# A change to a kernel

A Trainium2 kernel in raw Bass. Each change is traced through the code before it is run; then its result is given, and at the end why.

## The inputs

From the reference program:

~~~python
kernel_name = 'mk_adaln_d1_jaxref_r4_e501ff'
_drawn_inputs = setup_inputs
def setup_inputs(seed: int=0):
    np.random.seed(seed)
    _w = jnp.asarray
    def _L0_attn_setup():
        import jax, jax.numpy as jnp
        import numpy as np
        N_HEAD = 16
        key = jax.random.key(seed)
        k1, k2, k3 = jax.random.split(key, 3)
        B, T, C = (4, 512, 512)
        x = jax.random.normal(k1, (B, T, C), dtype=jnp.float32)
        W_attn = jax.random.normal(k2, (3 * C, C), dtype=jnp.float32) * 0.02
        W_proj = jax.random.normal(k3, (C, C), dtype=jnp.float32) * 0.02
        return {'x': x, 'W_attn': W_attn, 'W_proj': W_proj}
    _L0_attn_in = _L0_attn_setup()
    def _L0_ffn_setup():
        import jax, jax.numpy as jnp
        import numpy as np
        B, P = (32, 64)
        DIMS = [512, 1024, 1024, 512]
        key = jax.random.key(seed)
        ks = jax.random.split(key, 7)
        def lin(k, fan_out, fan_in):
            s = 1.0 / np.sqrt(fan_in)
            return jax.random.uniform(k, (fan_out, fan_in), jnp.float32, -s, s)
        return {'classifier_input': jax.random.normal(ks[0], (B, P, DIMS[0]), jnp.float32), 'W1': lin(ks[1], DIMS[1], DIMS[0]), 'b1': jax.random.uniform(ks[2], (DIMS[1],), jnp.float32, -0.02, 0.02), 'W2': lin(ks[3], DIMS[2], DIMS[1]), 'b2': jax.random.uniform(ks[4], (DIMS[2],), jnp.float32, -0.02, 0.02), 'W3': lin(ks[5], DIMS[3], DIMS[2]), 'b3': jax.random.uniform(ks[6], (DIMS[3],), jnp.float32, -0.02, 0.02)}
    _L0_ffn_in = _L0_ffn_setup()
    _L0_c = _w((lambda *s: np.random.randn(*s).astype(np.float32) * 0.05)(8, 512))
    _L0_wmod = _w((lambda *s: np.random.randn(*s).astype(np.float32) * 0.05)(512, 6 * 512) * 512 ** (-0.5))
    _d = {'L0_attn_x': _L0_attn_in['x'], 'L0_attn_W_attn': _L0_attn_in['W_attn'], 'L0_attn_W_proj': _L0_attn_in['W_proj'], 'L0_ffn_W1': _L0_ffn_in['W1'], 'L0_ffn_b1': _L0_ffn_in['b1'], 'L0_ffn_W2': _L0_ffn_in['W2'], 'L0_ffn_b2': _L0_ffn_in['b2'], 'L0_ffn_W3': _L0_ffn_in['W3'], 'L0_ffn_b3': _L0_ffn_in['b3'], 'L0_c': _L0_c, 'L0_wmod': _L0_wmod}
    _x0 = _d['L0_attn_x']
    _d['L0_attn_x'] = jax.random.normal(jax.random.fold_in(jax.random.key(seed), 1), (8, 512, 512), dtype=_x0.dtype)
    del _x0
    return _d
def setup_inputs(seed=0):
    import zlib
    import numpy as np
    out = dict(_drawn_inputs(seed))
    spreads = {}
    factors = {'L0_attn_W_attn': 8.0,
     'L0_attn_W_proj': 8.0,
     'L0_ffn_W1': 10.56,
     'L0_ffn_b1': 64.0,
     'L0_ffn_b2': 64.0,
     'L0_ffn_b3': 63.723,
     'L0_ffn_W2': 2.973}
    for name, (base, spread) in spreads.items():
        noise = np.random.default_rng([zlib.crc32(name.encode()), seed]).standard_normal(out[name].shape)
        drawn = base * np.exp(spread * noise) if base else spread * noise
        out[name] = jnp.asarray(drawn.astype(out[name].dtype))
    for name, factor in factors.items():
        out[name] = (out[name] * factor).astype(out[name].dtype)
    return out
~~~

## The kernel

This version passes the check below. Parts that the changes do not touch are left out, as marked.

~~~python
from contextlib import ExitStack
import concourse.bass as bass
from concourse import mybir
F32 = mybir.dt.float32
F32R = mybir.dt.float32r
F16 = mybir.dt.float16
BF16 = mybir.dt.bfloat16
ALU = mybir.AluOpType
ACT = mybir.ActivationFunctionType
AX = mybir.AxisListType
P = 128
B, T, C = 8, 512, 512
H, D = 16, 32
F = 1024
NC_ = C // P
NF = F // P
NT = T // P
PAIRS = H // 2
GROUPS = H // 4
UNITS = 5
SOFTMAX_SCALE = float(D) ** -0.5
P_SHIFT = 12 * 0.6931471805599453
# ... lines 23 to 25 left out
VW = 3 * D + 1
TERMS = ((0, 0), (0, 1), (1, 0))
def f32(ap):
    return ap.bitcast(F32)
def wait_apart(engine, sem, value, held):
    engine.wait_ge(*held)
    engine.wait_ge(sem, value)
class Memory:
    def __init__(self, nc, ctx):
        self.nc, self.ctx = nc, ctx
    def sb(self, name, shape, dt=F32):
        return self.ctx.enter_context(self.nc.sbuf_tensor(name, shape, dt))
    def banks(self, name, n):
        return [self.ctx.enter_context(self.nc.psum_tensor(f"{name}{i}", [P, 512], F32)) for i in range(n)]
    def sem(self, name):
        return self.ctx.enter_context(self.nc.semaphore(name))
def build(nc, x, wqkv_t, wproj_t, w1_t, b1_c, w2_t, b2_c, w3_t, b3, c_t, wmod, attn_dram, gate_dram, out):
    with ExitStack() as ctx:
        mem = Memory(nc, ctx)
        ident = mem.sb("ident", [P, P])
        mod_cols = mem.sb("mod_cols", [P, 2, 2 * NC_, B])
        with ExitStack() as attention_ctx:
            amem = Memory(nc, attention_ctx)
            wqkv = amem.sb("wqkv", [P, 2, NC_, 3 * C], F32R)
# ... lines 50 to 52 left out
            setup(nc, ident, mod_cols, wqkv, mask_qk, mask_kq, ident_bf, wqkv_t, c_t, wmod, gate_dram)
            attention(nc, amem, x, wqkv, ident, mask_qk, mask_kq, ident_bf, mod_cols, attn_dram)
        with ExitStack() as mlp_ctx:
            mmem = Memory(nc, mlp_ctx)
            wproj = mmem.sb("wproj", [P, 2, NC_, C], F32R)
            w1 = mmem.sb("w1", [P, 2, NC_, F], F32R)
            w2 = mmem.sb("w2", [P, 2, NF, F], F32R)
            w3 = mmem.sb("w3", [P, 2, NF, C], F32R)
            weights = ((wproj_t, wproj), (w1_t, w1), (w2_t, w2), (w3_t, w3))
            mlp(nc, mmem, x, attn_dram, gate_dram, weights, b1_c, b2_c, b3, ident, mod_cols, out)
def setup(nc, ident, mod_cols, wqkv, mask_qk, mask_kq, ident_bf, wqkv_t, c_t, wmod, gate_dram):
    SIX = 6 * C
    GATES = (2, 5)
    with ExitStack() as ctx:
        mem = Memory(nc, ctx)
        raw = mem.sb("wqkv_raw", [P, NC_, 3 * C])
# ... lines 69 to 72 left out
        flip = mem.sb("gate_abs", [B, 2, C])
        sign = mem.sb("gate_sign", [B, 2, C])
        gates = mem.sb("gates", [B, 2, C])
        psum = mem.banks("mod_psum", 7)
        c_in, gates_out = mem.sem("c_in"), mem.sem("gates_out")
        raw_in = [mem.sem(f"raw_in{c}") for c in range(NC_)]
        wm_in = [mem.sem(f"wm_in{c}") for c in range(NC_)]
        pool_step, exp_done, silu_step, mod_mm, rows_done = (
            mem.sem(n) for n in ("pool_step", "exp_done", "silu_step", "mod_mm", "rows_done"))
        gate_in, gate_step, col_mm, w_hi, w_lo = (
            mem.sem(n) for n in ("gate_in", "gate_step", "col_mm", "w_hi", "w_lo"))
        with nc.Block() as block:
            @block.sync
            def _(sp):
                sp.dma_start(cc[:], c_t.rearrange("(c p) b -> p c b", p=P)).then_inc(c_in, 16)
                for c in range(NC_):
                    sp.dma_start(raw[:, c, :], wqkv_t[c * P:(c + 1) * P, :]).then_inc(raw_in[c], 16)
                for c in range(NC_):
                    sp.dma_start(wm[:, c, :], wmod[c * P:(c + 1) * P, :]).then_inc(wm_in[c], 16)
                sp.wait_ge(gate_step, 5)
                sp.dma_start(gate_dram.rearrange("b (g n) -> b g n", g=2), gates[:]).then_inc(gates_out, 16)
                sp.wait_ge(gates_out, 16)
            @block.gpsimd
            def _(pool):
                nc.gpsimd.memset(ident[:], 0.0).then_inc(pool_step, 1)
# ... lines 98 to 101 left out
                for m in (ident, ident_bf):
# ... lines 103 to 109 left out
            def _(act):
                act.wait_ge(c_in, 16)
                nc.scalar.activation(silu[:], cc[:], ACT.Exp, scale=-1.0).then_inc(exp_done, 1)
                for c in range(NC_):
                    act.wait_ge(raw_in[c], 16)
                    nc.scalar.copy(wqkv[:, 0, c, :], raw[:, c, :]).then_inc(w_hi, 1)
                for j, plus in ((0, 0.0), (1, 1.0), (3, 0.0), (4, 1.0)):
                    act.wait_ge(mod_mm, j + 1)
                    nc.scalar.activation(rows[:, j * C:(j + 1) * C], psum[j][0:B, :], ACT.Identity, bias=plus)\
                        .then_inc(rows_done, 1)
            @block.vector
            def _(dve):
# ... lines 122 to 126 left out
                nc.vector.tensor_tensor(silu[:], silu[:], cc[:], ALU.mult).then_inc(silu_step, 1)
                for c in range(NC_):
                    dve.wait_ge(w_hi, c + 1)
                    nc.vector.tensor_tensor(wqkv[:, 1, c, :], raw[:, c, :], f32(wqkv[:, 0, c, :]), ALU.subtract)\
                        .then_inc(w_lo, 1)
                for j in GATES:
                    dve.wait_ge(mod_mm, j + 1)
                    nc.vector.tensor_copy(rows[:, j * C:(j + 1) * C], psum[j][0:B, :]).then_inc(gate_in, 1)
                dve.wait_ge(gate_in, 2)
                g = rows[:].rearrange("b (s j n) -> b s j n", s=2, j=3)[:, :, 2, :]
                nc.vector.tensor_scalar(sign[:], g, 0.0, 2.0, ALU.is_ge, ALU.mult).then_inc(gate_step, 1)
                nc.vector.scalar_tensor_tensor(out=flip[:], in0=g, scalar=-1.0, in1=g, op0=ALU.mult, op1=ALU.max)\
# ... lines 139 to 143 left out
                nc.vector.tensor_tensor(gates[:], sign[:], flip[:], ALU.mult).then_inc(gate_step, 1)
# ... lines 145 to 147 left out
            def _(pe):
                pe.wait_ge(silu_step, 3)
                for c in range(NC_):
                    pe.wait_ge(wm_in[c], 16)
                    for j in range(6):
                        mm = nc.tensor.matmul(psum[j][0:B, :], silu[:, c, :], wm[:, c, j * C:(j + 1) * C],
# ... lines 154 to 158 left out
                for s in range(2):
                    for j in range(2):
                        for c in range(NC_):
                            at = ((s * 2 + j) * NC_ + c) * B
                            src = (3 * s + j) * C + c * P
                            mm = nc.tensor.transpose(psum[6][:, at:at + B], rows[:, src:src + P], ident[0:B, 0:B])
                mm.then_inc(col_mm, 1)
BY_QUERY = ((0, 0, 3, 0), (1, 0, 2, 0), (1, 0, 0, 384), (2, 1, 3, 0), (3, 1, 2, 0), (3, 1, 0, 384),
            (4, 0, 1, 0), (4, 1, 1, 256))
BY_KEY = ((0, 0, 0, 0), (1, 0, 3, 0), (1, 0, 1, 128), (2, 1, 0, 0), (3, 1, 3, 0), (3, 1, 1, 128),
# ... lines 169 to 171 left out
def diagonals(bank, u, by_key):
    first = {t: col if by_key else col + P * t for u2, _, t, col in (BY_KEY if by_key else BY_QUERY) if u2 == u}
    if u in (0, 2):
        at = list(first.values())[0]
# ... lines 176 to 179 left out
    at = min(first.values())
# ... lines 181 to 183 left out
TURN, QK, V = "turn", "qk", "v"
def qk(f):
    return [(QK, f, c) for c in range(NC_)]
def values(g, t):
    return [(V, g, t, i) for i in range(2)]
NEXT_FROM = 4
SEQUENCE = [(TURN, c) for c in range(NC_)] + qk(0) + qk(1) + qk(2) + qk(3) + values(0, 0) + values(0, 1) \
# ... lines 191 to 193 left out
SLOT_ORDER = [(NEXT_FROM + i) % PAIRS for i in range(PAIRS)]
WORK = {p: [[] for _ in range(UNITS)] for p in SLOT_ORDER}
for i, p in enumerate(SLOT_ORDER):
    for j in range(PER_SLOT[i]):
        WORK[p][j * UNITS // PER_SLOT[i] if i else min(j, UNITS - 1)].append(SEQUENCE[sum(PER_SLOT[:i]) + j])
assert sum(PER_SLOT) == len(SEQUENCE)
def last_item(item):
    return item[0] == TURN or item[-1] == (NC_ - 1 if item[0] == QK else 1)
def unit_of(item):
    return item if item[0] == TURN else item[:-1]
ORDER = [unit_of(i) for i in SEQUENCE if last_item(i)]
LIN = len(ORDER)
assert LIN % 2 == 0
def attention(nc, mem, x, wqkv, ident, mask_qk, mask_kq, ident_bf, mod_cols, attn_dram):
    xt = mem.sb("x_tiles", [P, NT, C])
    stats = mem.sb("bn_stats", [P, NT, 6])
    mean_var = mem.sb("mean_var", [P, NT, 2])
    var_eps = mem.sb("var_eps", [P, NT])
    rstd = mem.sb("rstd", [P, NT])
    minus_half = mem.sb("minus_half", [P, NT])
    mod_now = mem.sb("mod_now", [P, 2 * NC_])
    full = mem.sb("full", [P, 2, T])
    h = mem.sb("h_parts", [P, 2, NC_, T], F32R)
    qk_parts = mem.sb("qk_parts", [P, 2, 2, 2, T], F32R)
# ... lines 218 to 225 stand in the diff
    o_sum = mem.sb("o_sum", [P, 2, NT, 2, D])
    o_rcp = mem.sb("o_rcp", [P, 2, NT, 2, 1])
    o = mem.sb("o_rows", [P, 2, NT, P])
    score_bank, key_bank, lin_bank = mem.banks("score", 2), mem.banks("key_score", 2), mem.banks("lin", 2)
    o_bank, turn_bank = mem.banks("o_bank", 1)[0], mem.banks("turn", 1)[0]
# ... lines 231 to 241 stand in the diff
                             "consts", "ones_ready"))
    o_out = [mem.sem(f"o_out{g}") for g in range(2)]
    LIN_CREDITS, SCORE_CREDITS, KEY_CREDITS, PV_CREDITS, SCALED_CREDITS, V_CREDITS = 2, 2, 2, 4, 2, 2
    O_CREDITS = 1
    STACK_DMAS = 3 * 4
    V_UNITS = 2 * NT
    def lin_no(n, unit):
        return LIN * n + ORDER.index(unit)
    def lin_bank_of(unit):
# ... lines 251 to 256 stand in the diff
        if p < lag:
            return None if first else (b - 1, p - lag + PAIRS)
        return (b, p - lag) if p - lag < PAIRS else None
    def work(b, p, u, more):
        if p >= PAIRS or (p >= NEXT_FROM and not more):
            return ()
        return [(b + 1 if p >= NEXT_FROM else b, item) for item in WORK[p][u]]
    def before_first():
        return [item for p in range(NEXT_FROM, PAIRS) for step in WORK[p] for item in step]
    TAIL = 4
    def over_batches(engine, slot):
        for p in range(PAIRS):
            slot(0, p, True, True)
        with engine.Fori(1, B - 1) as b:
            for p in range(PAIRS):
                slot(b, p, False, True)
        for p in range(PAIRS + TAIL):
            slot(B - 1, p, False, False)
    with nc.Block() as block:
        @block.sync
        def _(sp):
            def load_x(n):
                for t in range(NT):
                    sp.dma_start(xt[:, t, :], x[n, t * P:(t + 1) * P, :]).then_inc(x_in[t], 16)
            def load_stack(n, g):
                sp.wait_ge(lin_taken, LIN_CREDITS + lin_no(n, (QK, 2 * g + 1)) + 1)
                for block_row, (q_part, k_part) in enumerate(((0, 0), (1, 0), (0, 1))):
                    for j in range(4):
                        src = f32(qk_parts[32 * j:32 * j + 32, g % 2, :, :, :]).rearrange("p s l n -> p (s l) n")
                        step = 2 + k_part - q_part
                        sp.dma_start(f32(stack[32 * block_row:32 * block_row + 32, :, 4 * g + j, :]),
                                     src[:, q_part:q_part + step + 1:step, :]).then_inc(stack_in[g], 16)
            def after_item(n, item):
                if item[0] == QK and item[1] % 2 and last_item(item):
                    load_stack(n, item[1] // 2)
            for g in range(2):
                sp.sem_inc(o_out[g], 16)
            load_x(0)
            for item in before_first():
                after_item(0, item)
            def slot(b, p, first, more):
                if p == 0 and more:
                    wait_apart(sp, lin_done, lin_no(b, (TURN, NC_ - 1)) + 1, (o_out[0], 16))
                    load_x(b + 1)
# ... lines 301 to 306 stand in the diff
                        wait_apart(sp, o_scaled, SCALED_CREDITS + PAIRS * done[0] + done[1] + 1, (o_out[0], 16))
                        cols = slice(g * P, (g + 1) * P)
                        sp.dma_start(attn_dram[done[0], :, cols].rearrange("(t p) n -> p t n", p=P),
                                     o[:, g % 2]).then_inc(o_out[g % 2], 16)
            over_batches(sp, slot)
            for g in range(2):
                sp.wait_ge(o_out[g], 16 + 16 * B * GROUPS // 2)
        @block.gpsimd
        def _(pool):
            nc.gpsimd.memset(minus_half[:], -0.5).then_inc(consts, 1)
            pool.wait_ge(consts, 1)
            pool.sem_inc(lo_pool, len(LO_ON_POOL))
            pool.sem_inc(o_scaled, SCALED_CREDITS)
            def inverse_deviation(n):
                pool.wait_ge(var_ready, n + 1)
                nc.gpsimd.tensor_tensor(rstd[:], var_eps[:], minus_half[:], ALU.pow).then_inc(rstd_ready, 1)
            inverse_deviation(0)
            pool.wait_ge(rstd_ready, 1)
            nc.gpsimd.memset(f32(stack[3 * D:3 * D + 2, 1, :, :]), 1.0).then_inc(ones_ready, 1)
# ... lines 326 to 331 stand in the diff
                    if key and u in LO_ON_POOL:
                        pool.wait_ge(prob_ready, KEY_CREDITS + unit_no(*key, u) + 1)
                        nc.gpsimd.tensor_tensor(prob_lo[:, key[1] % 2, u, :], prob[:, u, :],
                                                prob_hi[:, key[1] % 2, u, :], ALU.subtract).then_inc(lo_pool, 1)
                    done = behind(b, p, 4, first)
                    if u == 0 and done:
                        n, q = done
                        pool.wait_ge(o_taken, O_CREDITS + H * n + 2 * q + 2)
                        g = q // 2
                        if q % 2 == 0:
                            pool.wait_ge(o_out[g % 2], 16 + 16 * (GROUPS // 2 * n + g // 2))
                        nc.gpsimd.tensor_tensor(
# ... lines 344 to 349 stand in the diff
        @block.scalar
# ... lines 351 to 363 stand in the diff
                def heads(ap):
                    return ap.rearrange("p (h d) -> p h d", d=D)
                hs = slice(g * H // 2, (g + 1) * H // 2)
                nc.scalar.copy(v[:, t, hs, D:2 * D], heads(lin_bank_of((V, g, t))[:, 0:C // 2])).then_inc(lin_act, 1)
                act.wait_ge(lin_taken, LIN_CREDITS + lin_no(n, (V, g, t)) + 1)
                nc.scalar.copy(v[:, t, hs, 2 * D:3 * D], heads(full[:, ORDER.index((V, g, t)) % 2, 0:C // 2]))\
                    .then_inc(v_mid_ready, 1)
            def after_item(n, item, very_first=False):
                if not last_item(item):
                    return
                unit = unit_of(item)
# ... lines 375 to 377 left out
                act.wait_ge(lin_done, lin_no(n, unit) + 1)
                if item[0] == TURN:
# ... lines 380 to 384 left out
            for item in before_first():
                after_item(0, item, very_first=True)
            def slot(b, p, first, more):
                for u in range(UNITS):
                    key = behind(b, p, 2, first)
                    if key:
                        n, q = key
                        bank = key_bank[(UNITS * q + u) % 2]
                        act.wait_ge(key_done, unit_no(n, q, u) + 1)
                        if u == 0:
                            act.wait_ge(pv_done, PV_CREDITS + H * n + 2 * (q - 2) + 2)
                        nc.scalar.activation(prob_hi[:, q % 2, u, :], bank[:], ACT.Exp, scale=SOFTMAX_SCALE,
                                             bias=P_SHIFT)
                        if u in LO_ON_DVE:
                            act.wait_ge(lo_dve, len(LO_ON_DVE) * (PAIRS * n + q) + LO_ON_DVE.index(u) + 1)
                        else:
                            act.wait_ge(lo_pool, len(LO_ON_POOL) * (PAIRS * n + q) + LO_ON_POOL.index(u) + 1)
                        nc.scalar.activation(prob[:, u, :], bank[:], ACT.Exp, scale=SOFTMAX_SCALE, bias=P_SHIFT)\
                            .then_inc(prob_ready, 1)
                    turned = behind(b, p, 1, first)
# ... lines 405 to 417 stand in the diff
        @block.vector
        def _(dve):
            dve.sem_inc(lin_taken, LIN_CREDITS)
            dve.sem_inc(v_split, V_CREDITS)
            dve.sem_inc(score_taken, SCORE_CREDITS)
            dve.sem_inc(lo_dve, len(LO_ON_DVE))
            dve.sem_inc(o_taken, O_CREDITS)
            def row_stats(n, tiles):
# ... lines 426 to 430 left out
                    nc.vector.bn_aggr(mean_var[:, t, :], stats[:, t, :]).then_inc(aggr_done, 1)
            def variance(n):
                dve.wait_ge(aggr_done, NT * (n + 1))
                nc.vector.tensor_scalar_add(var_eps[:], mean_var[:, :, 1], EPS).then_inc(var_ready, 1)
                nc.vector.tensor_copy(mod_now[:], mod_cols[:, 0, :, n]).then_inc(mod_ready, 1)
            def normalise(n):
                dve.wait_ge(rstd_ready, n + 1)
                for t in range(NT):
# ... lines 439 to 446 stand in the diff
                nc.vector.tensor_tensor(qk_parts[:, f // 2 % 2, f % 2, 1, :], lin_bank_of((QK, f))[:],
                                        f32(qk_parts[:, f // 2 % 2, f % 2, 0, :]), ALU.subtract).then_inc(lin_taken, 1)
            def heads(ap):
# ... lines 450 to 465 stand in the diff
                dve.wait_ge(lin_act, lin_no(n, unit_of(item)) + 1)
                if item[0] == TURN:
                    split_h(n, item[1])
                elif item[0] == QK:
# ... lines 470 to 484 stand in the diff
                    dve.wait_ge(o_scaled, PAIRS * n + q + 1)
                parts = o_bank[:, 0:NT * VW].rearrange("p (t w) -> p t w", t=NT)
                nc.vector.tensor_reduce(o_sum[:, q % 2, :, hh, :],
                                        parts[:, :, 0:3 * D].rearrange("p t (k d) -> p t d k", k=3),
                                        axis=AX.X, op=ALU.add)
                nc.vector.reciprocal(o_rcp[:, q % 2, :, hh, :], parts[:, :, 3 * D:VW]).then_inc(o_taken, 1)
            def slot(b, p, first, more):
                for u in range(UNITS):
                    weighted = behind(b, p, 3, first)
                    if weighted and u in (2, 4):
                        gather_output(*weighted, u // 2 - 1)
                    if p < PAIRS:
                        bank = score_bank[(UNITS * p + u) % 2]
                        dve.wait_ge(score_done, unit_no(b, p, u) + 1)
                        if u == 4:
                            last = nc.vector.reduce_max(row_max[:, p % 2, :, 1],
                                                        bank[:].rearrange("p (h k) -> p h k", h=2), AX.X)
                        else:
                            for _, hh, t, col in (r for r in BY_QUERY if r[0] == u):
# ... lines 504 to 514 stand in the diff
                        nc.vector.tensor_tensor(prob_lo[:, key[1] % 2, u, :], prob[:, u, :],
# ... lines 516 to 530 stand in the diff
                        row_stats(b + 1, (2, 3))
                        variance(b + 1)
                    if more and (p, u) == (3, 0):
                        normalise(b + 1)
            over_batches(dve, slot)
        @block.tensor
        def _(pe):
            def turn(n, c):
                if c == 0:
                    pe.wait_ge(x_norm, NT * (n + 1))
                bank = lin_bank_of((TURN, c))
                for t in range(NT):
                    mm = nc.tensor.transpose(bank[:, t * P:(t + 1) * P], xt[:, t, c * P:(c + 1) * P], ident[:])
                return mm
            def qk_terms(n, f, c):
                if f == 0:
                    pe.wait_ge(lin_taken, LIN_CREDITS + lin_no(n, (TURN, c)) + 1)
                at = (f % 2) * C + (f // 2) * P
                for k, (wl, hl) in enumerate(TERMS):
                    mm = nc.tensor.matmul(lin_bank_of((QK, f))[:], wqkv[:, wl, c, at:at + P], h[:, hl, c, :],
                                          start=(c == 0 and k == 0), stop=(c == NC_ - 1 and k == 2))
                return mm
            def v_terms(g, t, i):
                at = 2 * C + g * C // 2
                for c in (2 * i, 2 * i + 1):
                    for k, (wl, hl) in enumerate(TERMS):
                        mm = nc.tensor.matmul(lin_bank_of((V, g, t))[:, 0:C // 2], h[:, hl, c, t * P:(t + 1) * P],
                                              wqkv[:, wl, c, at:at + C // 2],
                                              start=(c == 0 and k == 0), stop=(c == NC_ - 1 and k == 2))
# ... lines 560 to 566 stand in the diff
                    mm = qk_terms(n, item[1], item[2])
                else:
                    mm = v_terms(*item[1:])
                if last_item(item):
                    mm.then_inc(lin_done, 1)
            pe.sem_inc(pv_done, PV_CREDITS)
            for item in before_first():
                do_item(0, item)
            pe.wait_ge(ones_ready, 2)
            def masks(b, p, u, key):
                if p < PAIRS:
                    bank = score_bank[(UNITS * p + u) % 2]
                    pe.wait_ge(score_taken, unit_no(b, p, u) + 1)
                    nc.tensor.matmul(diagonals(bank, u, False), ident_bf[:], mask_for(mask_qk, u),
                                     start=True, stop=False, skip_group_check=True)
                if key:
                    bank = key_bank[(UNITS * key[1] + u) % 2]
                    pe.wait_ge(prob_ready, unit_no(*key, u) + 1)
                    nc.tensor.matmul(diagonals(bank, u, True), ident_bf[:], mask_for(mask_kq, u),
                                     start=True, stop=False, skip_group_check=True)
            def scores_by_query(b, p, u):
                bank = score_bank[(UNITS * p + u) % 2]
                if u == 0:
                    pe.wait_ge(stack_in[p // 2], 16 * STACK_DMAS * (b + 1))
                for _, hh, t, col in (r for r in BY_QUERY if r[0] == u):
                    head, n = 2 * p + hh, P * (t + 1)
                    mm = nc.tensor.matmul(bank[:, col:col + n], stack[0:3 * D, 0, head, t * P:(t + 1) * P],
                                          stack[0:3 * D, 1, head, 0:n], start=False, stop=True,
                                          skip_group_check=True)
                mm.then_inc(score_done, 1)
# ... lines 597 to 603 stand in the diff
                                          stack[0:3 * D + 2, 0, head, t * P:T], start=False, stop=True,
                                          skip_group_check=True)
                mm.then_inc(key_done, 1)
            def weighted_values(b, p, hh):
                head = 2 * p + hh
                if hh == 0:
                    pe.wait_ge(lo_dve, len(LO_ON_DVE) * (PAIRS * b + p + 2))
                    pe.wait_ge(lo_pool, len(LO_ON_POOL) * (PAIRS * b + p + 2))
                    if p % (PAIRS // 2) == 0:
                        pe.wait_ge(v_split, V_CREDITS + V_UNITS * b + NT * (p // (PAIRS // 2) + 1))
                pe.wait_ge(o_taken, O_CREDITS + H * b + head)
                place = {t: (u, col) for u, h2, t, col in BY_KEY if h2 == hh}
                for i in range(NT):
                    for j in range(i + 1):
                        u, col = place[j]
                        at = col + P * (i - j)
                        for part, low in ((prob_hi, 0), (prob_lo, D)):
                            mm = nc.tensor.matmul(o_bank[:, i * VW + low:(i + 1) * VW], part[:, p % 2, u, at:at + P],
                                                  v[:, j, head, low:VW], start=(j == 0 and part is prob_hi),
                                                  stop=(j == i and part is prob_lo))
                mm.then_inc(pv_done, 1)
            def slot(b, p, first, more):
                for u in range(UNITS):
                    key = behind(b, p, 2, first)
                    masks(b, p, u, key)
                    if p < PAIRS:
                        scores_by_query(b, p, u)
                    if key:
                        scores_by_key(*key, u)
# ... lines 633 to 642 stand in the diff
                    weighted = behind(b, p, 3, first)
                    if weighted and u in (1, 3):
                        weighted_values(*weighted, u // 2)
            over_batches(pe, slot)
CH = 256
CT = CH // P
HALVES = T // CH
FB = NC_ + 2 * NF
TB = NC_ + 2 * CT
PROJ_AFTER = 2
NORM_AFTER = 4
def mlp(nc, mem, x, attn_dram, gate_dram, weights, b1_c, b2_c, b3, ident, mod_cols, out):
    (_, wproj), (_, w1), (_, w2), (_, w3) = weights
    ga = mem.sb("gate_attn", [P, C])
    gb = mem.sb("gate_mlp", [P, C])
    b3_rows = mem.sb("b3_rows", [P, C])
    b1_cols = mem.sb("b1_cols", [P, NF])
    b2_cols = mem.sb("b2_cols", [P, NF])
    mod_now = mem.sb("mlp_mod_now", [P, 2 * NC_])
    at = mem.sb("attn_tiles", [P, CT, C])
    xt = mem.sb("res_tiles", [P, HALVES, CT, C])
    a = mem.sb("turned", [P, 2, NC_, CH], F32R)
# ... lines 665 to 669 left out
    full = mem.sb("mlp_full", [P, 2, CH])
    gated = mem.sb("gated", [P, C])
# ... lines 672 to 681 left out
    strip_in = [mem.sem(f"strip_in{i}") for i in range(8)]
    w_hi, w_split = mem.sem("mlp_w_hi"), mem.sem("mlp_w_split")
# ... lines 684 to 686 left out
    const_in, ga_in, gb_in = mem.sem("const_in"), mem.sem("ga_in"), mem.sem("gb_in")
    at_in = mem.sem("at_in")
    res_in = [mem.sem(f"res_in{h}") for h in range(HALVES)]
    out_done = [mem.sem(f"out_done{h}") for h in range(HALVES)]
    (f_done, f_act, f_hi, f_split, t_done, t_act, t_taken, gate_step, x2_ready, stats_done, aggr_done, var_ready,
     rstd_ready, x_norm, mod_ready, out_step, out_ready, consts) = (mem.sem(n) for n in (
# ... lines 693 to 722 left out
    with nc.Block() as block:
        @block.sync
        def _(sp):
            def load_gate(tile, b, which, sem):
                sp.dma_start(tile[:], gate_dram[b:b + 1, which * C:(which + 1) * C].to_broadcast([P, C])
                             if isinstance(b, int) else
                             gate_dram[bass.ds(b, 1), which * C:(which + 1) * C].to_broadcast([P, C])).then_inc(sem, 16)
            def load_attn(b, half):
                sp.dma_start(at[:], tiles(attn_dram, b, half)).then_inc(at_in, 16)
            def load_x(b, half):
                sp.dma_start(xt[:, half], tiles(x, b, half)).then_inc(res_in[half], 16)
            held = (out_done[0], 16)
            load_attn(0, 0)
            for i, (src, _, c) in enumerate(strips):
                over = strip_at[i] + src.shape[1] - RING_WORDS
                if over > 0:
                    sp.wait_ge(w_split, sum(a < over for a in strip_at))
                sp.dma_start(strip(i), src[c * P:(c + 1) * P, :]).then_inc(strip_in[i % 8], 16)
                if i == PROJ_READY - 1:
                    load_x(0, 0)
                    load_gate(ga, 0, 0, ga_in)
                    sp.dma_start(b1_cols[:], b1_c).then_inc(const_in, 16)
                if i == W1_READY + 3:
                    sp.wait_ge(f_done, rows_no(0, NC_))
                    load_attn(0, 1)
                if i == W1_READY + 1:
                    load_gate(gb, 0, 1, gb_in)
                    sp.dma_start(b2_cols[:], b2_c).then_inc(const_in, 16)
                    sp.dma_start(b3_rows[:], b3.to_broadcast([P, C])).then_inc(const_in, 16)
            def chunk(k, b, half, more):
                nb, nh = following(b, half)
                if more:
                    if not (k_is_first(k)):
                        wait_apart(sp, f_done, rows_no(k, NC_), held)
                        load_attn(nb, nh)
                    wait_apart(sp, out_done[nh], 16 * (b + half + 1), held)
                    load_x(nb, nh)
                    if nh == 0:
                        wait_apart(sp, t_taken, T_CREDITS + proj_no(k, CT), held)
                        load_gate(ga, nb, 0, ga_in)
                if more and nh == 0:
                    sp.wait_ge(out_ready, CT * (k + 1))
                    load_gate(gb, nb, 1, gb_in)
            over_chunks(sp, chunk)
# ... lines 767 to 779 left out
        def _(act):
            act.sem_inc(f_act, F_CREDITS)
            for half in range(HALVES):
                act.sem_inc(out_done[half], 16)
            def turned_hi(k, c, at_no):
                act.wait_ge(t_done, turned_no(k, c) + 1)
                nc.scalar.copy(a[:, 0, c, :], tbank[at_no % 4][:, 0:CH]).then_inc(t_act, 1)
            def modulate(k, b, c):
# ... lines 788 to 791 left out
                nc.scalar.activation(full[:, c % 2, :], fbank[c % 4][:, 0:CH], ACT.Identity,
                                     scale=mod_now[:, NC_ + c:NC_ + c + 1], bias=mod_now[:, c:c + 1])\
                    .then_inc(f_act, 1)
            def hidden(k, layer, f):
                act.wait_ge(f_done, layer_no(k, layer, f) + 1)
                act.wait_ge(f_split, layer_no(k, layer, f) + 1)
                bias = (b1_cols, b2_cols)[layer - 1]
                nc.scalar.activation(full[:, f % 2, :], fbank[f % 4][:, 0:CH], ACT.Relu, bias=bias[:, f:f + 1])\
                    .then_inc(f_act, 1)
            def strips_hi(first, end):
                for i in range(first, end):
                    act.wait_ge(strip_in[i % 8], 16 * (i // 8 + 1))
                    nc.scalar.copy(strips[i][1][:, 0, strips[i][2], :], strip(i)).then_inc(w_hi, 1)
# ... lines 805 to 833 left out
        def _(dve):
            dve.sem_inc(f_split, FULL_CREDITS)
            dve.sem_inc(t_taken, T_CREDITS)
            def turned_lo(k, c, at_no):
                dve.wait_ge(t_act, NC_ * k + c + 1)
                nc.vector.tensor_tensor(a[:, 1, c, :], tbank[at_no % 4][:, 0:CH], f32(a[:, 0, c, :]), ALU.subtract)\
                    .then_inc(t_taken, 1)
            def split(dst, c, number, ring):
                dve.wait_ge(f_act, F_CREDITS + number + 1)
                nc.vector.tensor_copy(dst[:, 0, c, :], full[:, ring, :]).then_inc(f_hi, 1)
                dve.wait_ge(f_hi, number + 1)
                nc.vector.tensor_tensor(dst[:, 1, c, :], full[:, ring, :], f32(dst[:, 0, c, :]), ALU.subtract)\
                    .then_inc(f_split, 1)
            def add_attention(k, b, half, t, at_no):
# ... lines 848 to 850 left out
                nc.vector.tensor_tensor(gated[:], tbank[at_no % 4][:], ga[:], ALU.mult).then_inc(t_taken, 1)
# ... lines 852 to 861 left out
            def normalise(k, b, half):
                dve.wait_ge(rstd_ready, k + 1)
                for t in range(CT):
                    nc.vector.tensor_scalar(at[:, t, :], xt[:, half, t, :], mean_var[:, t, 0:1], rstd[:, t:t + 1],
                                            ALU.subtract, ALU.mult).then_inc(x_norm, 1)
                if half == 0:
                    nc.vector.tensor_copy(mod_now[:], mod_cols[:, 1, :, b]).then_inc(mod_ready, 1)
            def finish(k, b, half, t, more):
# ... lines 870 to 876 left out
                nc.vector.tensor_tensor(gated[:], gated[:], gb[:], ALU.mult).then_inc(out_step, 1)
                dve.wait_ge(out_step, CT * k + t + 1)
                nc.vector.tensor_tensor(xt[:, half, t, :], xt[:, half, t, :], gated[:], ALU.add).then_inc(out_ready, 1)
            def strips_lo(first, end):
                for i in range(first, end):
                    _, dst, c = strips[i]
                    dve.wait_ge(w_hi, i + 1)
                    nc.vector.tensor_tensor(dst[:, 1, c, :], strip(i), f32(dst[:, 0, c, :]), ALU.subtract)\
# ... lines 885 to 923 left out
        def _(pe):
            def turn_attention(k, c, at_no):
# ... lines 926 to 928 left out
                for t in range(CT):
                    mm = nc.tensor.transpose(tbank[at_no % 4][:, t * P:(t + 1) * P], at[:, t, c * P:(c + 1) * P],
                                             ident[:])
                mm.then_inc(t_done, 1)
            def turn_rows(k, c):
# ... lines 934 to 936 left out
                for t in range(CT):
                    mm = nc.tensor.transpose(fbank[c % 4][:, t * P:(t + 1) * P], at[:, t, c * P:(c + 1) * P], ident[:])
                mm.then_inc(f_done, 1)
            def token_rows(weights, data, chunks, t, bank, number, ready):
                pe.wait_ge(t_taken, number + 1)
                for c in range(chunks):
                    if t == 0:
                        ready(c)
                    for i, (wl, dl) in enumerate(TERMS):
# ... lines 946 to 954 left out
            def hidden(k, layer, f):
                weights, data, chunks = ((w1, a, NC_), (w2, y1, NF))[layer - 1]
                pe.wait_ge(f_act, layer_no(k, layer, f) + 1)
                for c in range(chunks):
                    if f == 0:
                        pe.wait_ge(f_split, FULL_CREDITS + 1 + (rows_no(k, c) if layer == 1 else layer_no(k, 1, c)))
                    for i, (wl, dl) in enumerate(TERMS):
# ... lines 962 to 994 left out
def kernel(L0_attn_x, L0_attn_W_attn, L0_attn_W_proj, L0_ffn_W1, L0_ffn_b1, L0_ffn_W2, L0_ffn_b2, L0_ffn_W3,
# ... lines 996 to 999 left out
    arrays = {
# ... lines 1001 to 1003 left out
        "w3_t": np.asarray(L0_ffn_W3).T, "b3": np.asarray(L0_ffn_b3).reshape(1, C),
# ... lines 1005 to 1016 left out
~~~

## The check

Each version is built for the chip and then run in the instruction-level simulator with its race detector on. The run must end, and the outputs must be finite and agree with the reference within bounds. A version can fail by a data race, a semaphore race, a deadlock, NaN or inf, wrong values, a read of memory that it has not written, or a refusal by the build. The simulator fills memory that was never written with NaN and refuses most reads of bytes that still belong to an earlier tile.

## Change 1, to the kernel above

~~~diff
--- before.py
+++ after.py
@@ -218,8 +218,7 @@
     stack = mem.sb("stack", [P, 2, H, T], F32R)
     v = mem.sb("v_parts", [P, NT, H, VW], BF16)
     row_max = mem.sb("row_max", [P, 2, 2, NT])
-    neg_max = mem.sb("neg_max", [P, 2, 2, 2 * NT])
-    max_rows = mem.sb("max_rows", [4 * NT, 2, P], F32R)
+    max_rows = mem.sb("max_rows", [2 * NT, 2, P], F32R)
     prob = mem.sb("prob", [P, UNITS, 512])
     prob_hi = mem.sb("prob_hi", [P, 2, UNITS, 512], F16)
     prob_lo = mem.sb("prob_lo", [P, 2, UNITS, 512], F16)
@@ -231,11 +230,11 @@
     x_in = [mem.sem(f"x_in{t}") for t in range(NT)]
     aggr_done, var_ready, rstd_ready, x_norm, mod_ready = (
         mem.sem(n) for n in ("aggr_done", "var_ready", "rstd_ready", "x_norm", "mod_ready"))
-    lin_done, lin_act, h_hi, lin_taken = (mem.sem(n) for n in ("lin_done", "lin_act", "h_hi", "lin_taken"))
+    lin_done, lin_act, lin_taken = (mem.sem(n) for n in ("lin_done", "lin_act", "lin_taken"))
     v_mid_ready, v_split = (mem.sem(n) for n in ("v_mid_ready", "v_split"))
     stack_in = [mem.sem(f"stack_in{g}") for g in range(GROUPS)]
-    score_done, score_taken, max_hi, max_ready, turn_done, turn_taken = (
-        mem.sem(n) for n in ("score_done", "score_taken", "max_hi", "max_ready", "turn_done", "turn_taken"))
+    score_done, score_taken, max_hi, turn_done, turn_taken = (
+        mem.sem(n) for n in ("score_done", "score_taken", "max_hi", "turn_done", "turn_taken"))
     max_in = [mem.sem(f"max_in{p}") for p in range(PAIRS)]
     key_done, prob_ready, lo_dve, lo_pool, pv_done, o_taken, o_scaled, consts, ones_ready = (
         mem.sem(n) for n in ("key_done", "prob_ready", "lo_dve", "lo_pool", "pv_done", "o_taken", "o_scaled",
@@ -251,6 +250,10 @@
         return lin_bank[ORDER.index(unit) % 2]
     def v_no(n, g, t):
         return V_UNITS * n + NT * g + t
+    def v_before(g, t):
+        place = ORDER.index((V, g, t))
+        return max([NT * o[1] + o[2] + 1 for i, o in enumerate(ORDER[:place]) if o[0] == V and (place - i) % 2 == 0],
+                   default=0)
     def unit_no(b, p, u):
         return PAIRS * UNITS * b + UNITS * p + u
     def behind(b, p, lag, first):
@@ -301,6 +304,13 @@
                 for u in range(UNITS):
                     for n, item in work(b, p, u, more):
                         after_item(n, item)
+                    turned = behind(b, p, 1, first)
+                    if u == 2 and turned:
+                        n, q = turned
+                        wait_apart(sp, turn_taken, 1 + PAIRS * n + q + 1, (o_out[0], 16))
+                        for part in range(2):
+                            sp.dma_start(f32(stack[3 * D + part:3 * D + part + 1, 0, 2 * q:2 * q + 2, :]),
+                                         f32(max_rows[:, part, :])).then_inc(max_in[q], 16)
                     done = behind(b, p, 4, first)
                     if u == 1 and done and done[1] % 2:
                         g = done[1] // 2
@@ -326,6 +336,17 @@
             pool.wait_ge(ones_ready, 1)
             nc.gpsimd.memset(v[:, :, :, 3 * D:VW], 1.0).then_inc(ones_ready, 1)
             pool.wait_ge(ones_ready, 2)
+            def v_lowest(n, item):
+                if item[0] != V or not last_item(item):
+                    return
+                g, t = item[1:3]
+                hs = slice(g * H // 2, (g + 1) * H // 2)
+                rest = full[:, ORDER.index((V, g, t)) % 2, 0:C // 2].rearrange("p (h d) -> p h d", d=D)
+                pool.wait_ge(v_mid_ready, v_no(n, g, t) + 1)
+                nc.gpsimd.tensor_tensor(v[:, t, hs, 0:D], rest, v[:, t, hs, 2 * D:3 * D], ALU.subtract)\
+                    .then_inc(v_split, 1)
+            for item in before_first():
+                v_lowest(0, item)
             def slot(b, p, first, more):
                 for u in range(UNITS):
                     key = behind(b, p, 2, first)
@@ -344,6 +365,8 @@
                             o[:, g % 2, :, q % 2 * 2 * D:(q % 2 + 1) * 2 * D].rearrange("p t (h d) -> p t h d", h=2),
                             o_sum[:, q % 2], o_rcp[:, q % 2].to_broadcast([P, NT, 2, D]), ALU.mult)\
                             .then_inc(o_scaled, 1)
+                    for n, item in work(b, p, u, more):
+                        v_lowest(n, item)
                     if p == 2 and u == 4 and more:
                         inverse_deviation(b + 1)
             over_batches(pool, slot)
@@ -351,13 +374,17 @@
         def _(act):
             act.sem_inc(prob_ready, KEY_CREDITS)
             act.sem_inc(turn_taken, 1)
+            act.sem_inc(max_in[PAIRS - 1], 32)
             def modulate(n, c):
                 if c == 0:
                     act.wait_ge(mod_ready, n + 1)
                     act.wait_ge(v_split, V_CREDITS + V_UNITS * n)
-                nc.scalar.activation(full[:, c % 2, :], lin_bank_of((TURN, c))[:], ACT.Identity,
-                                     scale=mod_now[:, NC_ + c:NC_ + c + 1], bias=mod_now[:, c:c + 1])\
-                    .then_inc(lin_act, 1)
+                if c >= 2:
+                    act.wait_ge(lin_taken, LIN_CREDITS + lin_no(n, (TURN, c - 2)) + 1)
+                for made in (full[:, c % 2, :], h[:, 0, c, :]):
+                    last = nc.scalar.activation(made, lin_bank_of((TURN, c))[:], ACT.Identity,
+                                                scale=mod_now[:, NC_ + c:NC_ + c + 1], bias=mod_now[:, c:c + 1])
+                last.then_inc(lin_act, 1)
             def qk_hi(f):
                 nc.scalar.copy(qk_parts[:, f // 2 % 2, f % 2, 0, :], lin_bank_of((QK, f))[:]).then_inc(lin_act, 1)
             def v_high_parts(n, g, t):
@@ -405,13 +432,9 @@
                     if u == 1 and turned:
                         n, q = turned
                         act.wait_ge(turn_done, PAIRS * n + q + 1)
-                        nc.scalar.copy(max_rows[:, q % 2, :], turn_bank[0:4 * NT, 0:P]).then_inc(turn_taken, 1)
-                        act.wait_ge(turn_taken, 1 + PAIRS * n + q + 1)
-                        for part in range(2):
-                            act.dma_start(
-                                f32(stack[3 * D + part:3 * D + part + 1, 0, 2 * q:2 * q + 2, :]),
-                                f32(max_rows[2 * NT * part:2 * NT * (part + 1), q % 2, :]))\
-                                .then_inc(max_in[q], 16)
+                        act.wait_ge(max_in[(q - 1) % PAIRS], 32 * (n + 1 if q else n))
+                        nc.scalar.activation(max_rows[:, 0, :], turn_bank[0:2 * NT, 0:P], ACT.Copy, scale=-1.0)\
+                            .then_inc(max_hi, 1)
                     for n, item in work(b, p, u, more):
                         after_item(n, item)
             over_batches(act, slot)
@@ -439,8 +462,6 @@
                     nc.vector.tensor_scalar(xt[:, t, :], xt[:, t, :], mean_var[:, t, 0:1], rstd[:, t:t + 1],
                                             ALU.subtract, ALU.mult).then_inc(x_norm, 1)
             def split_h(n, c):
-                nc.vector.tensor_copy(h[:, 0, c, :], full[:, c % 2, :]).then_inc(h_hi, 1)
-                dve.wait_ge(h_hi, NC_ * n + c + 1)
                 nc.vector.tensor_tensor(h[:, 1, c, :], full[:, c % 2, :], f32(h[:, 0, c, :]), ALU.subtract)\
                     .then_inc(lin_taken, 1)
             def qk_lo(f):
@@ -450,16 +471,12 @@
                 return ap.rearrange("p (h d) -> p h d", d=D)
             def v_rest(n, g, t):
                 hs = slice(g * H // 2, (g + 1) * H // 2)
-                dve.wait_ge(v_split, V_CREDITS + v_no(n, g, t) - 1)
+                before = v_before(g, t)
+                if before:
+                    dve.wait_ge(v_split, V_CREDITS + V_UNITS * n + before)
                 rest = heads(full[:, ORDER.index((V, g, t)) % 2, 0:C // 2])
                 nc.vector.tensor_tensor(rest, heads(lin_bank_of((V, g, t))[:, 0:C // 2]), v[:, t, hs, D:2 * D],
                                         ALU.subtract).then_inc(lin_taken, 1)
-            def v_lowest(n, g, t):
-                hs = slice(g * H // 2, (g + 1) * H // 2)
-                rest = heads(full[:, ORDER.index((V, g, t)) % 2, 0:C // 2])
-                dve.wait_ge(v_mid_ready, v_no(n, g, t) + 1)
-                nc.vector.tensor_tensor(v[:, t, hs, 0:D], rest, v[:, t, hs, 2 * D:3 * D],
-                                        ALU.subtract).then_inc(v_split, 1)
             def after_item(n, item):
                 if not last_item(item):
                     return
@@ -470,15 +487,11 @@
                     qk_lo(item[1])
                 else:
                     v_rest(n, item[1], item[2])
-            def step_after_item(n, item):
-                if item[0] == V and last_item(item):
-                    v_lowest(n, item[1], item[2])
             row_stats(0, range(NT))
             variance(0)
             normalise(0)
             for item in before_first():
                 after_item(0, item)
-                step_after_item(0, item)
             def gather_output(n, q, hh):
                 dve.wait_ge(pv_done, PV_CREDITS + H * n + 2 * q + hh + 1)
                 if hh == 0:
@@ -504,11 +517,6 @@
                                 last = nc.vector.reduce_max(row_max[:, p % 2, hh, t:t + 1],
                                                             bank[:, col:col + P * (t + 1)], AX.X)
                         last.then_inc(score_taken, 1)
-                    if not (first and p == u == 0):
-                        earlier = (work(b, p, u - 1, more) if u else work(b, p - 1, UNITS - 1, more) if p
-                                   else [(b, item) for item in WORK[PAIRS - 1][UNITS - 1]])
-                        for n, item in earlier:
-                            step_after_item(n, item)
                     key = behind(b, p, 2, first)
                     if key and u in LO_ON_DVE:
                         dve.wait_ge(prob_ready, KEY_CREDITS + unit_no(*key, u) + 1)
@@ -516,15 +524,13 @@
                                                 prob_hi[:, key[1] % 2, u, :], ALU.subtract).then_inc(lo_dve, 1)
                     for n, item in work(b, p, u, more):
                         after_item(n, item)
-                    if p < PAIRS and u == UNITS - 1:
-                        dve.wait_ge(score_taken, SCORE_CREDITS + unit_no(b, p, UNITS))
-                        peak = row_max[:, p % 2].rearrange("p h t -> p (h t)")
-                        nc.vector.tensor_scalar_mul(neg_max[:, p % 2, 0, :].bitcast(F32R), peak, -1.0)\
-                            .then_inc(max_hi, 1)
-                        dve.wait_ge(max_hi, PAIRS * b + p + 1)
+                    turned = behind(b, p, 1, first)
+                    if u == 2 and turned:
+                        n, q = turned
+                        dve.wait_ge(max_hi, PAIRS * n + q + 1)
                         nc.vector.scalar_tensor_tensor(
-                            out=neg_max[:, p % 2, 1, :].bitcast(F32R), in0=peak, scalar=-1.0,
-                            in1=neg_max[:, p % 2, 0, :], op0=ALU.mult, op1=ALU.subtract).then_inc(max_ready, 1)
+                            out=max_rows[:, 1, :], in0=turn_bank[0:2 * NT, 0:P], scalar=-1.0,
+                            in1=f32(max_rows[:, 0, :]), op0=ALU.mult, op1=ALU.subtract).then_inc(turn_taken, 1)
                     if more and (p, u) == (1, 1):
                         row_stats(b + 1, (0, 1))
                     if more and (p, u) == (1, 3):
@@ -560,7 +566,11 @@
                 return mm
             def do_item(n, item):
                 if item[0] == TURN or item[-1] == 0:
-                    pe.wait_ge(lin_taken, lin_no(n, unit_of(item)) + 1)
+                    place = ORDER.index(unit_of(item))
+                    if ORDER[place - 2][0] == TURN:
+                        pe.wait_ge(lin_act, lin_no(n, unit_of(item)) - 1)
+                    else:
+                        pe.wait_ge(lin_taken, lin_no(n, unit_of(item)) + 1)
                 if item[0] == TURN:
                     mm = turn(n, item[1])
                 elif item[0] == QK:
@@ -597,7 +607,7 @@
             def scores_by_key(b, p, u):
                 bank = key_bank[(UNITS * p + u) % 2]
                 if u == 0:
-                    pe.wait_ge(max_in[p], 32 * (b + 1))
+                    pe.wait_ge(max_in[p], (64 if p == PAIRS - 1 else 32) + 32 * b)
                 for _, hh, t, col in (r for r in BY_KEY if r[0] == u):
                     head, n = 2 * p + hh, T - P * t
                     mm = nc.tensor.matmul(bank[:, col:col + n], stack[0:3 * D + 2, 1, head, t * P:(t + 1) * P],
@@ -633,10 +643,10 @@
                     turned = behind(b, p, 1, first)
                     if u == 1 and turned:
                         n, q = turned
-                        pe.wait_ge(max_ready, PAIRS * n + q + 1)
+                        pe.wait_ge(score_taken, SCORE_CREDITS + unit_no(n, q, UNITS))
                         pe.wait_ge(turn_taken, PAIRS * n + q + 1)
-                        nc.tensor.transpose(turn_bank[0:4 * NT, 0:P],
-                                            neg_max[:, q % 2, :, :].rearrange("p l m -> p (l m)"), ident[:])\
+                        nc.tensor.transpose(turn_bank[0:2 * NT, 0:P],
+                                            row_max[:, q % 2].rearrange("p h t -> p (h t)"), ident[:])\
                             .then_inc(turn_done, 1)
                     for n, item in work(b, p, u, more):
                         do_item(n, item)
~~~

### Trace

1. Hunks in order.
- `neg_max` goes. `max_rows` becomes [8, 2, 128] with one buffer, and its middle index is now hi/lo.
- `h_hi` and `max_ready` go. Five names unpack from five strings, and three from three.
- `v_before` is new.
- SP takes over the two row DMAs at u == 2, after a wait on `turn_taken`.
- Pool takes `v_lowest`, which increments `v_split`.
- Act credits `max_in[7]` by 32, writes `full` and `h[:, 0]` in `modulate`, and writes `max_rows[:, 0]` from `turn_bank`.
- DVE loses the h copy, `v_lowest` and the negation. It writes `max_rows[:, 1]` and increments `turn_taken`.
- PE may wait on `lin_act` for a linear bank, transposes `row_max`, and waits `max_in[7]` at 64 + 32b.

2. Layout of the maxima. `row_max[:, q % 2]` is [128, (h t)], so its transpose is [8, 128] with row 4·hh + t. The DMA target `stack[96+part, 0, 2q:2q+2, :]` is [1, 2, 512]. The source order (hh, t, p) gives column 128t + p. Both hold 1024 elements, in matching order. Act writes the rounded -peak. DVE computes peak·(-1) minus that value, with one PSUM input and one SBUF input. The two parts sum to -peak as before. `ACT.Copy` with `scale=-1.0` fits `func(scale * in + bias)`, which the Trainium skill (ScalarE: Activation LUTs) gives for an ACTIVATE. For Copy in particular it does not say more than that it has its own operand handling, so a small risk remains.

3. Is `row_max` complete at the transpose? PE waits `SCORE_CREDITS + unit_no(n, q, UNITS)`, for (0,0) 2 + 5 = 7, which is all five units. The table covers t = 3; 2, 0; 3; 2, 0; then t = 1 for both heads, so all eight columns are written. DVE rewrites the same half at pair q+2, after `score_done` of that pair. PE signals that after the transpose of q in slot q+1. Both directions are ordered.

4. `turn_bank` and its counts. PE's first wait is `turn_taken >= 1`, Act's credit. Act then waits `turn_done >= 1` and increments `max_hi`. DVE waits 1 and raises `turn_taken` to 2. SP waits 1 + 0 + 0 + 1 = 2, and PE's next transpose also waits 2. At (1,0), PE waits 9 and SP waits 10. DVE's first increment can only follow PE's first wait, so the credit cannot be confused with it. Act and DVE read the bank in turn, so they cannot collide.

5. Is the single `max_rows` buffer safe from the DMAs that read it? For q = 1..7 Act waits `max_in[q-1] >= 32(n+1)`, the exact total. For q = 0 it waits `max_in[7] >= 32n`. The credit `act.sem_inc(max_in[PAIRS - 1], 32)` makes the real total after batch n-1 equal to 32 + 32n. At n = 1 the wait for 32 is met by the credit alone, so this wait does not protect the DMAs of (0,7).

6. Something else must order it. Act also waits `turn_done` for (1,0). PE issues that transpose in slot (1, p=1) at u = 1. In the same slot at u = 0 `key` is `behind(1, 1, 2)` = (0,7), and `scores_by_key` waits `max_in[7] >= 64 + 0`. That is the credit plus both DMAs of (0,7), each complete. PE takes its waits in order, so `turn_done` carries this to Act and then through `max_hi` to DVE. At n = 7 PE's wait is 64 + 192 = 256 against Act's 224, and the true total is 256. The short wait is therefore redundant. At that moment no increment of `max_in[7]` is outstanding: the next DMAs need the `turn_taken` of (n,7). The wait for 0 at n = 0 is trivially met.

7. Rows 96 and 97 of `stack` being overwritten in the next batch: the DMA follows `turn_taken`, which follows PE's transpose, issued long after the key scores of the old batch. The Trainium skill (TensorE: Matmul & The Clock Gate) says MATMULs complete in program order, so those reads are over.

8. PE's new bank wait. At place 2, `ORDER[0]` is TURN and the wait is `lin_act >= 1`; at place 5 it is 4, TURN 3 done. Act increments `lin_act` once per unit, on the last of its reads. DVE's `split_h` reads only `full` and `h`, so Act is the bank's sole reader. Other places keep `lin_taken >= lin_no + 1`, and for V and QK units that includes DVE's read.

9. `full` and `h` under `modulate`. For c = 2 Act waits 2 + LIN·n + 0 + 1, which is `split_h` of TURN 0. For c = 0 it waits for all of the previous batch's `v_split`, whose last reader is Pool. `h[:, 0, c]` is written after `lin_done` of the TURN, behind every V matmul of the old batch on PE. The QK reader at f = 0 waits `lin_taken` of TURN c, which follows `lin_act`, so both h parts have landed. The first activation has no increment, but ScalarE is strict FIFO and the second one's completion covers it.

10. `v_rest` against readers of `full`. V(0,0) has place 8, with no earlier even V, so `before` = 0. The slot's last user is TURN 2, read by DVE itself in an earlier split; PE waits for that split's `lin_taken` before V(0,0), and this reaches DVE through `lin_done` and `lin_act`. V(0,1) at place 9 is the same with TURN 3. A later V waits for Pool's count of its last same-parity V. Pool waits `v_mid_ready`, which comes after Act's read of `full`, so both readers are covered. Numbering relies on V units in g, t order; the rest of `SEQUENCE` is left out, but `v_mid_ready` already counts by `v_no`.

11. Pool's new operation takes F32 `full` and BF16 `v`, all in SBUF, each [128, 8, 32]. It is legal for an engine that may not touch PSUM. `v[..., 2D:3D]` is written by Act under `v_mid_ready`. Protection of old `v` values from Act's overwrite comes from its `lin_done` wait, since PE issues the old batch's weighted values first, by a placement that lies partly in lines left out; Pool writes only after Act. Pool's writes reach PE through `v_split` at 2 + 8b + 4 for pair 0. The `v_split` credit comes from DVE before its first `lin_taken` increment, hence before any Pool increment.

12. Could the moved waits form a cycle?
- SP at (p, 2) needs DVE at (p, 2), which needs Act at (p, 1), which needs PE's transpose at (p, 1), issued before PE's items there.
- PE needs these rows only at (p+1, 0).
- DVE's V items need Pool's earlier V; Pool needs Act's mid copy of that V, and Act needs DVE's earlier rest.
- Pool's `o_taken` and `o_out` waits refer to slot p-1 and older.
- `inverse_deviation` at (2, 4) precedes DVE's `normalise` at (3, 0).
- In the tail, slot 8 gives `turned` = (7,7), and slot 9 gives None on every engine.
Every edge points backwards.

13. Forecast. Each new access closes. The riskiest is Act's overwrite of `max_rows` at q = 0, where its own wait is one round short; PE's `pe.wait_ge(max_in[p], (64 if p == PAIRS - 1 else 32) + 32 * b)` before the transpose closes it. What remains is builder strictness over the scaled Copy and the left-out lines. A pass is expected.

Verdict before the run: it passes the check (chance of passing: 84 in 100).

### Result

The version passed the check. It also gave the right result on a Trainium2 chip.

## Why change 1 passed

A near version failed with a data race:

~~~text
RaceCondition: Single-core race (core 0)
WRITE(full) without proper synchronization with prior op READ(full) which is Pool instruction #21, but this WRITE is only synchronized with Pool instructions through #20.
Prior Instruction I-610 :  PL TensorTensor wait:S[v_mid_ready]>=3 out=[dt.bfloat16@v_parts_set+3104:[[6208, 128], [97, 8], [1, 32]]] in=[dt.float32@full_set:[[1024, 128], [1, 256]], dt.bfloat16@v_parts_set+3168:[[6208, 128], [97, 8], [1, 32]]] op=AluOpType.subtract  update:S[v_split]++1
[cut]
~~~

From that version to this one:

~~~diff
--- before.py
+++ after.py
@@ -251,4 +251,8 @@
     def v_no(n, g, t):
         return V_UNITS * n + NT * g + t
+    def v_before(g, t):
+        place = ORDER.index((V, g, t))
+        return max([NT * o[1] + o[2] + 1 for i, o in enumerate(ORDER[:place]) if o[0] == V and (place - i) % 2 == 0],
+                   default=0)
     def unit_no(b, p, u):
         return PAIRS * UNITS * b + UNITS * p + u
@@ -468,5 +472,7 @@
             def v_rest(n, g, t):
                 hs = slice(g * H // 2, (g + 1) * H // 2)
-                dve.wait_ge(v_split, V_CREDITS + v_no(n, g, t) - 1)
+                before = v_before(g, t)
+                if before:
+                    dve.wait_ge(v_split, V_CREDITS + V_UNITS * n + before)
                 rest = heads(full[:, ORDER.index((V, g, t)) % 2, 0:C // 2])
                 nc.vector.tensor_tensor(rest, heads(lin_bank_of((V, g, t))[:, 0:C // 2]), v[:, t, hs, D:2 * D],
~~~

The easiest place to break was the reuse of a half of `full` once its last reader became Pool. In the earlier kernel `v_lowest` ran on DVE, the same queue as the next writer `v_rest`. The wait on `V_CREDITS + v_no(n, g, t) - 1` could then be short, because DVE's `lin_act` wait, through PE's `score_taken` wait, already covered its own read.

With Pool reading, that wait covers only the units up to two before. It suffices only if consecutive V units lie in different halves. `full` is indexed by `ORDER.index((V, g, t)) % 2`, and other units can stand between two V units.

The message names the unordered pair: Pool's read with `wait:S[v_mid_ready]>=3`, the third V unit, and a write of `full` synchronized only through Pool #20. The read has no offset in `full`, so it is in half 0. The writer is likely `v_rest` of the fourth V unit, placed in the same half. Its old wait in batch 0 was 2 + 3 - 1 = 4, two credits and two Pool increments.

`v_before` instead takes the latest earlier V of the same parity. In that placement it gives 3, and the wait becomes 5, which requires the third unit's read. The rule comes from the code and the message: a writer must be ordered behind the last reader of its own half, here by a wait on its count or through waits of other engines.

The trace in hindsight. Step 10 decided it: a later V waits for Pool's count of its last V of the same parity, and both readers are covered.

Step 11 has one false statement: the `v_split` credit comes "before its first `lin_taken` increment". DVE issues `dve.sem_inc(lin_taken, LIN_CREDITS)` first and `dve.sem_inc(v_split, V_CREDITS)` second. The credit precedes only the `lin_taken` increments made by compute. Pool's first `v_split` increment still follows those, so the conclusion stands.

Steps 10 and 11 leaned on left-out lines for the rest of `SEQUENCE` and for the placement behind the guard on old `v` values. The pass settles for the checker, and the correct chip run supports for that run, the open doubt of step 2 about the Copy with `scale=-1.0`.

To carry over. When the last read of a ring slot moves to another engine, recount the writer's wait against the previous user of that same slot. A fixed distance in unit numbers can miss that user when other units share the ring's parity.
